# A change to a kernel

A Trainium2 kernel in Tile for eight cores. Each change is traced through the code before it is run; then its result is given, and at the end why.

## The reference

~~~python
import numpy as np
import jax
import jax.numpy as jnp
def _softmax(x, axis=-1):
    return jax.nn.softmax(x, axis=axis)
def _gelu(x):
    return jax.nn.gelu(x, approximate=True)
def _silu(x):
    return jax.nn.silu(x)
def _sigmoid(x):
    return jax.nn.sigmoid(x)
def _layernorm(x, axis=-1, eps=1e-05):
    m = jnp.mean(x, axis=axis, keepdims=True)
    v = jnp.var(x, axis=axis, keepdims=True)
    return (x - m) / jnp.sqrt(v + eps)
def _scatter_add(tgt, idx, src, axis=0):
    return tgt.at[idx].add(src)
def _segment_sum(src, seg, n):
    return jax.ops.segment_sum(src, seg, n)
kernel_name = 'mk_cond_resid_d1_seqx_r2_b8e4bc'
def setup_float32(seed: int=0):
    np.random.seed(seed)
    _w = jnp.asarray
    def _rec_inputs():
        import jax
        import jax.numpy as jnp
        _rk = jax.random.key(0)
        x = 7.22e-05 + 1 * jax.random.normal(jax.random.fold_in(_rk, 1), (128, 128, 512), jnp.float32)
        _lenS = 128 - jax.random.randint(jax.random.fold_in(_rk, 7), (128,), 0, max(1, 128 // 4) + 1, jnp.int32)
        _lenS2 = 128 - jax.random.randint(jax.random.fold_in(_rk, 8), (128,), 0, max(1, 128 // 4) + 1, jnp.int32)
        cond_8 = jax.random.uniform(jax.random.fold_in(_rk, 11), (128, 8), jnp.float32, 0.0, 0.999837)
        return (x, cond_8)
    x, cond_8 = _rec_inputs()
    def _L0_cond_setup():
        import jax, jax.numpy as jnp
        import numpy as np
        key = jax.random.key(0)
        k1, k2, k3, k4, k5 = jax.random.split(key, 5)
        B, N, T, O, G = (32, 128, 512, 512, 8)
        x = jax.random.normal(k1, (B, N, T), dtype=jnp.float32)
        y = jax.random.uniform(k2, (B, G), dtype=jnp.float32)
        weight = jax.random.normal(k3, (G, O, T), dtype=jnp.float32) * (1.0 / np.sqrt(T))
        mask = jax.random.uniform(k4, (O, T), dtype=jnp.float32)
        bias = jax.random.normal(k5, (O,), dtype=jnp.float32)
        return {'x': x, 'y': y, 'weight': weight, 'mask': mask, 'bias': bias}
    _L0_cond_all = _L0_cond_setup()
    _L0_cond_in = {k: v for k, v in _L0_cond_all.items() if k in ('weight', 'mask', 'bias')}
    del _L0_cond_all
    return {'x': x, 'cond_8': cond_8, 'L0_cond_weight': _L0_cond_in['weight'], 'L0_cond_mask': _L0_cond_in['mask'], 'L0_cond_bias': _L0_cond_in['bias']}
def reference_float32(x, cond_8, L0_cond_weight, L0_cond_mask, L0_cond_bias):
    import jax
    import jax.numpy as jnp
    def _L0_cond_ref(x, y, weight, mask, bias):
        import jax, jax.numpy as jnp
        import numpy as np
        masked_w = weight * mask[None, :, :]
        w_bot = jnp.einsum('bg,got->bot', y, masked_w)
        return jnp.einsum('bnt,bot->bno', x, w_bot) + bias
    x = x + _L0_cond_ref(x, cond_8, L0_cond_weight, L0_cond_mask, L0_cond_bias)
    return x
_drawn_inputs = setup_float32
def setup_float32(seed=0):
    import zlib
    import numpy as np
    out = dict(_drawn_inputs(seed))
    spreads = {}
    factors = {}
    for name, (base, spread) in spreads.items():
        noise = np.random.default_rng([zlib.crc32(name.encode()), seed]).standard_normal(out[name].shape)
        drawn = base * np.exp(spread * noise) if base else spread * noise
        out[name] = jnp.asarray(drawn.astype(out[name].dtype))
    for name, factor in factors.items():
        out[name] = (out[name] * factor).astype(out[name].dtype)
    return out
def setup_inputs():
    return {k: jnp.asarray(v).astype(jnp.bfloat16) for k, v in setup_float32(0).items()}
def reference(**inputs):
    out = reference_float32(**{k: v.astype(jnp.float32) for k, v in inputs.items()})
    return jax.tree.map(lambda v: v.astype(jnp.bfloat16), out)
~~~

## The kernel

This version passes the check below.

~~~python
import numpy as np
import ml_dtypes
from concourse import mybir
from concourse.libnrt import get_dma_mask_from_physical
from concourse.replica_groups import CoreAddress, logical_to_physical_core_id
BF = mybir.dt.bfloat16
F32 = mybir.dt.float32
MULT = mybir.AluOpType.mult
ADD = mybir.AluOpType.add
PE, ACT, DVE, POOL, SP = (
    mybir.EngineType.PE,
    mybir.EngineType.Activation,
    mybir.EngineType.DVE,
    mybir.EngineType.Pool,
    mybir.EngineType.SP,
)
def input_shard_spec():
    return {
        "x": (("core_a", "core_b", "hbm"), None, None),
        "cond_8": (("core_a", "core_b", "hbm"), None),
    }
def _phys(arm, rank):
    return logical_to_physical_core_id(arm.logical - arm.logical % 8 + rank, arm.node_id_4)
def _consts():
    c = np.zeros((128, 144), np.float32)
    c[:, :128] = np.eye(128)
    for p in range(128):
        c[p, 128 + p // 8] = 1.0
    return c.astype(ml_dtypes.bfloat16)
def kernel(tc, ins, outs):
    nc = tc.nc
    x, y, w = ins["x"], ins["cond_8"], ins["L0_cond_weight"]
    mask, bias, out = ins["L0_cond_mask"], ins["L0_cond_bias"], outs[0]
    cdram = nc.inline_tensor(_consts(), name="consts")
    with (
        tc.sbuf_pool(name="keep", bufs=1) as keep,
        tc.sbuf_pool(name="wbp", bufs=6) as wbp,
        tc.psum_pool(name="pf", bufs=4) as pf,
        tc.psum_pool(name="po", bufs=2) as po,
        tc.psum_pool(name="pt", bufs=2) as pt,
    ):
        recv = keep.tile([128, 7, 8, 1024], BF, name="recv")
        cst = keep.tile([128, 144], BF, name="cst")
        ysb = keep.tile([16, 8], BF, name="ysb")
        brow = keep.tile([1, 512], BF, name="brow")
        ones = keep.tile([1, 128], BF, name="ones")
        yrep = keep.tile([16, 16, 8], BF, name="yrep")
        ybd = keep.tile([128, 16, 16], BF, name="ybd")
        bsb = keep.tile([128, 512], BF, name="bsb")
        xs = [[keep.tile([128, 4, 256], BF, name=f"x{u}{h}") for h in range(2)] for u in range(4)]
        xt = [keep.tile([128, 4, 4, 128], BF, name=f"xt{u}") for u in range(4)]
        wq = [keep.tile([128, 8, 512], BF, name=f"w{q}") for q in range(4)]
        mt = [keep.tile([128, 4, 128], BF, name=f"mt{q}") for q in range(4)]
        ident, delta = cst[:, :128], cst[:, 128:144]
        mraw = xt[3][:].rearrange("p t b n -> p t (b n)")
        shared = [recv[:], wq[2][:], wq[3][:]]
        with (
            tc.manual_schedule(engines={PE, ACT, DVE, POOL, SP}),
            tc.collective(replica_groups=[list(range(8))], shared_outs=shared, sems=20) as cc,
        ):
            def load_x(u, b0=0, b1=4):
                for h in range(2):
                    nc.sync.dma_start(
                        out=xs[u][h][:, b0:b1, :],
                        in_=x[4 * u + b0 : 4 * u + b1, :, 256 * h : 256 * h + 256].rearrange("b n o -> n b o"),
                    )
            def load_m(h):
                nc.sync.dma_start(
                    out=mraw[:, 2 * h : 2 * h + 2, :],
                    in_=mask[256 * h : 256 * h + 256, :].rearrange("(s p) t -> p s t", p=128),
                )
            def load_w(q, c0=0, c1=8):
                nc.sync.dma_start(
                    out=wq[q][:, c0:c1, :].rearrange("p c t -> p (c t)"),
                    in_=w[:, 128 * q : 128 * q + 128, :].rearrange("g (j c) t -> j g c t", c=8)[:, :, c0:c1, :]
                    .rearrange("j g c t -> j g (c t)"),
                )
            def push(arm, out_ap, in_ap, sem):
                root = _phys(arm, 0)
                cc.remote_dma(
                    out_ap,
                    in_ap,
                    remote_sem=sem,
                    pid=CoreAddress.from_physical(root).pnc,
                    routing_id=arm.pa.rid,
                    dma_engine_mask=get_dma_mask_from_physical(arm.pa.phys, root),
                )
            def engines(arm, rank):
                return bin(get_dma_mask_from_physical(_phys(arm, rank), _phys(arm, 0))).count("1")
            def weights():
                return wbp.tile([128, 4, 4, 128], BF, name="wb")
            def bank():
                return pf.tile([128, 512], F32, name="fp")
            nc.gpsimd.memset(ones[:], 1.0)
            nc.sync.dma_start(out=cst[:], in_=cdram[:])
            load_w(0, 0, 4)
            nc.sync.dma_start(out=ysb[:], in_=y[:])
            load_m(0)
            nc.sync.dma_start(out=brow[:], in_=bias[:].unsqueeze(0))
            load_x(0, 0, 2)
            load_w(0, 4, 8)
            load_w(1, 0, 6)
            load_w(1, 6, 8)
            load_x(0, 2, 4)
            load_x(1)
            load_x(2)
            zero = weights()
            nc.vector.memset(zero[:, 0], 0.0)
            wp = bank()
            for _ in range(9):
                nc.tensor.matmul(
                    wp[:],
                    zero[:, 0, 0, :],
                    zero[:, 0].rearrange("p b o -> p (b o)"),
                    start=True,
                    stop=True,
                    skip_group_check=True,
                )
            yp = po.tile([128, 512], F32, name="op")
            nc.vector.tensor_copy(yrep[:], ysb[:].unsqueeze(1).to_broadcast([16, 16, 8]))
            nc.tensor.matmul(
                yp[:, :16], yrep[:].rearrange("b j g -> b (j g)"), ident[:16, :16], start=True, stop=True
            )
            nc.vector.tensor_tensor(
                out=ybd[:],
                in0=yp[:, :16].unsqueeze(2).to_broadcast([128, 16, 16]),
                in1=delta.unsqueeze(1).to_broadcast([128, 16, 16]),
                op=MULT,
            )
            def mask_t(h):
                p = pt.tile([128, 1024], BF, name="tp")
                for s in range(2):
                    for t in range(4):
                        nc.tensor.transpose(
                            p[:, (4 * s + t) * 128 : (4 * s + t) * 128 + 128],
                            mraw[:, 2 * h + s, 128 * t : 128 * t + 128],
                            ident,
                        )
                for s in range(2):
                    nc.scalar.copy(mt[2 * h + s][:].rearrange("p t o -> p (t o)"), p[:, 512 * s : 512 * s + 512])
            def bias_rows():
                p = po.tile([128, 512], F32, name="op")
                nc.tensor.matmul(p[:], ones[:], brow[:], start=True, stop=True)
                nc.vector.tensor_copy(bsb[:], p[:])
            def x_t(u, pairs=(0, 1)):
                for pair in pairs:
                    p = pt.tile([128, 1024], BF, name="tp")
                    for t in range(4):
                        for bb in range(2):
                            nc.tensor.transpose(
                                p[:, (2 * t + bb) * 128 : (2 * t + bb) * 128 + 128],
                                xs[u][t // 2][:, 2 * pair + bb, 128 * (t % 2) : 128 * (t % 2) + 128],
                                ident,
                            )
                    nc.scalar.copy(
                        xt[u][:, :, 2 * pair : 2 * pair + 2, :],
                        p[:].rearrange("p (t b n) -> p t b n", t=4, b=2),
                    )
            def add_bias(u, h, b0=0, b1=4):
                nc.gpsimd.tensor_tensor(
                    out=xs[u][h][:, b0:b1, :],
                    in0=xs[u][h][:, b0:b1, :],
                    in1=bsb[:, 256 * h : 256 * h + 256].unsqueeze(1).to_broadcast([128, b1 - b0, 256]),
                    op=ADD,
                )
            def form_mm(p, u, q, t, c0=0, c1=8):
                pv = p[:].rearrange("p (b j c) -> p c b j", b=4, c=8)
                for c in range(c0, c1):
                    nc.tensor.matmul(
                        pv[:, c],
                        wq[q][:, c, 128 * t : 128 * t + 128],
                        ybd[:, 4 * u : 4 * u + 4, :],
                        start=True,
                        stop=True,
                        skip_group_check=True,
                    )
            def form_out(p, wb, q, t, act, b0=0, b1=4):
                src = p[:].rearrange("p (b o) -> p b o", b=4)[:, b0:b1, :]
                dst = wb[:, t, b0:b1, :]
                msk = mt[q][:, t, :].unsqueeze(1).to_broadcast([128, b1 - b0, 128])
                if act:
                    nc.scalar.copy(dst, src)
                    src = dst
                nc.vector.tensor_tensor(out=dst, in0=src, in1=msk, op=MULT)
            def form(u, q, acts):
                wb = weights()
                for t in range(4):
                    p = bank()
                    form_mm(p, u, q, t)
                    form_out(p, wb, q, t, acts[t])
                return wb
            def main(u, q, wb, b0=0, b1=4):
                h, s = q // 2, q % 2
                p = po.tile([128, 512], F32, name="op")
                for b in range(b0, b1):
                    for t in range(4):
                        nc.tensor.matmul(
                            p[:, 128 * b : 128 * b + 128],
                            xt[u][:, t, b, :],
                            wb[:, t, b, :],
                            start=t == 0,
                            stop=t == 3,
                            skip_group_check=True,
                        )
                xv = xs[u][h][:, b0:b1, 128 * s : 128 * s + 128]
                pv = p[:].rearrange("p (b o) -> p b o", b=4)[:, b0:b1, :]
                nc.vector.tensor_tensor(out=xv, in0=pv, in1=xv, op=ADD)
            slots = {}
            def ship(u, h, b0=0, b1=4):
                i = len(slots)
                slots[i] = None
                k = 4 * h + u
                for arm in tc.SwitchCoreId([POOL, SP], n=128):
                    rank = arm.logical % 8
                    if rank:
                        push(
                            arm,
                            recv[:, rank - 1, k, 256 * b0 : 256 * b1],
                            xs[u][h][:, b0:b1, :].rearrange("n b o -> n (b o)"),
                            cc.sems[2 * i + (rank > 3)],
                        )
                        first = 3 if rank == 2 else 2
                        if i == 1:
                            nc.gpsimd.memset(xs[3][0][:1, 0, :1], 0.0)
                            load_x(3)
                            load_m(1)
                        elif i == 2:
                            nc.gpsimd.memset(wq[first][:1, 0, :1], 0.0)
                            load_w(first)
                        elif i == 3:
                            if rank < 3:
                                flat = wq[first][:].rearrange("p c t -> p (c t)")
                                push(arm, flat, flat, cc.sems[17 + rank])
                            nc.gpsimd.memset(wq[5 - first][:1, 0, :1], 0.0)
                            load_w(5 - first)
                    else:
                        if i == 0:
                            cc.wait_entry_barrier(synchronizes=shared)
                        if i == 3:
                            for r in (1, 2):
                                cc.wait_inc(cc.sems[17 + r], engines(arm, r), acquire=[wq[1 + r][:]])
                        for far, peers in enumerate((range(1, 4), range(4, 8))):
                            cc.wait_inc(
                                cc.sems[2 * i + far],
                                sum(engines(arm, r) for r in peers),
                                acquire=[recv[:, r - 1, k, 256 * b0 : 256 * b1] for r in peers],
                            )
                        for r in range(8):
                            if r == 0:
                                src = xs[u][h][:, b0:b1, :]
                            else:
                                src = recv[:, r - 1, k, 256 * b0 : 256 * b1].rearrange("n (b o) -> n b o", o=256)
                            first = 16 * r + 4 * u
                            nc.sync.dma_start(
                                out=out[first + b0 : first + b1, :, 256 * h : 256 * h + 256].rearrange("b n o -> n b o"),
                                in_=src,
                            )
                            if r == 0 and i == 0:
                                load_x(3)
                                load_m(1)
            mask_t(0)
            wa, wc = weights(), weights()
            ps = [bank() for _ in range(4)]
            for t in range(4):
                form_mm(ps[t], 0, 0, t, 0, 4)
            bias_rows()
            x_t(0, (0,))
            add_bias(0, 0, 0, 2)
            for t in range(4):
                form_mm(ps[t], 0, 0, t, 4, 8)
                form_out(ps[t], wa, 0, t, t % 2)
            ps = [bank() for _ in range(4)]
            for t in range(4):
                form_mm(ps[t], 0, 1, t, 0, 6)
            main(0, 0, wa, 0, 2)
            for t in range(4):
                form_mm(ps[t], 0, 1, t, 6, 8)
                form_out(ps[t], wc, 1, t, t % 2, 0, 2)
            main(0, 1, wc, 0, 2)
            ship(0, 0, 0, 2)
            x_t(0, (1,))
            add_bias(0, 0, 2, 4)
            for t in range(4):
                form_out(ps[t], wc, 1, t, t % 2, 2, 4)
            main(0, 0, wa, 2, 4)
            main(0, 1, wc, 2, 4)
            ship(0, 0, 2, 4)
            x_t(1)
            add_bias(1, 0)
            stages = [(u, 2 * h + s) for h, us in ((0, (1, 2, 3)), (1, (0, 1, 2, 3))) for u in us for s in range(2)]
            prev = None
            for u, q in stages:
                wb = form(u, q, (0, 1, 0, 1) if q < 2 else (1, 1, 0, 1))
                if q == 0 and u < 3:
                    if u == 2:
                        mask_t(1)
                    x_t(u + 1)
                    add_bias(u + 1, 0)
                if q == 1:
                    add_bias(u - 1, 1)
                if (u, q) == (0, 3):
                    add_bias(3, 1)
                if prev:
                    main(*prev)
                    if prev[1] % 2:
                        ship(prev[0], prev[1] // 2)
                prev = (u, q, wb)
            main(*prev)
            ship(3, 1)
~~~

## The check

Each version is built for the chip and then run in the instruction-level simulator with its race detector on. The run must end, and the outputs must be finite and agree with the reference within bounds. A version can fail by a data race, a semaphore race, a deadlock, NaN or inf, wrong values, a read of memory that it has not written, or a refusal by the build. The simulator fills memory that was never written with NaN and refuses most reads of bytes that still belong to an earlier tile. Tile gives a tile its slot at its first write; tiles of one tag take their slots in the order in which the code first writes them, while other ready work may be reordered; a deadlock over slots is found when the kernel is built. The race detector takes semaphore waits and drains, with what follows from them, as order. Queue order serves between TensorE's matmuls and transposes, except in the row-tile case below; on another engine it does not order a compute instruction's write after an earlier compute instruction's read, whatever the distance. It also counts as data races, when nothing orders them, two engines on one PSUM bank and 32-partition quadrant, reads included; two matmuls from different row tiles of one tiling mode into one bank and quadrant; and two Pool instructions in which different Q7 cores both read or both write the same 16 partitions, the cores being counted from each operand's start partition. A wait on an engine's compute instruction covers its earlier compute instructions. Most reads of SBUF or PSUM bytes last written under another tensor's name are refused, padding included.

## Change 1, to the kernel above

~~~diff
--- before.py
+++ after.py
@@ -174,32 +174,37 @@
                         stop=True,
                         skip_group_check=True,
                     )
-            def form_out(p, wb, q, t, act, b0=0, b1=4):
-                src = p[:].rearrange("p (b o) -> p b o", b=4)[:, b0:b1, :]
-                dst = wb[:, t, b0:b1, :]
-                msk = mt[q][:, t, :].unsqueeze(1).to_broadcast([128, b1 - b0, 128])
-                if act:
+            def form_out(ps, wb, q, b0=0, b1=4):
+                def parts(t):
+                    return (
+                        wb[:, t, b0:b1, :],
+                        ps[t][:].rearrange("p (b o) -> p b o", b=4)[:, b0:b1, :],
+                        mt[q][:, t, :].unsqueeze(1).to_broadcast([128, b1 - b0, 128]),
+                    )
+                for t in (1, 3):
+                    dst, src, _ = parts(t)
                     nc.scalar.copy(dst, src)
-                    src = dst
-                nc.vector.tensor_tensor(out=dst, in0=src, in1=msk, op=MULT)
-            def form(u, q, acts):
-                wb = weights()
-                for t in range(4):
-                    p = bank()
-                    form_mm(p, u, q, t)
-                    form_out(p, wb, q, t, acts[t])
-                return wb
+                for t in (0, 2):
+                    dst, src, msk = parts(t)
+                    nc.vector.tensor_tensor(out=dst, in0=src, in1=msk, op=MULT)
+            def form_end(wb, q, b0=0, b1=4):
+                nc.vector.tensor_tensor(
+                    out=wb[:, 1::2, b0:b1, :],
+                    in0=wb[:, 1::2, b0:b1, :],
+                    in1=mt[q][:, 1::2, :].unsqueeze(2).to_broadcast([128, 2, b1 - b0, 128]),
+                    op=MULT,
+                )
             def main(u, q, wb, b0=0, b1=4):
                 h, s = q // 2, q % 2
                 p = po.tile([128, 512], F32, name="op")
-                for b in range(b0, b1):
-                    for t in range(4):
+                for i, t in enumerate((0, 2, 1, 3)):
+                    for b in range(b0, b1):
                         nc.tensor.matmul(
                             p[:, 128 * b : 128 * b + 128],
                             xt[u][:, t, b, :],
                             wb[:, t, b, :],
-                            start=t == 0,
-                            stop=t == 3,
+                            start=i == 0,
+                            stop=i == 3,
                             skip_group_check=True,
                         )
                 xv = xs[u][h][:, b0:b1, 128 * s : 128 * s + 128]
@@ -268,20 +273,22 @@
             add_bias(0, 0, 0, 2)
             for t in range(4):
                 form_mm(ps[t], 0, 0, t, 4, 8)
-                form_out(ps[t], wa, 0, t, t % 2)
+            form_out(ps, wa, 0)
+            form_end(wa, 0)
             ps = [bank() for _ in range(4)]
             for t in range(4):
                 form_mm(ps[t], 0, 1, t, 0, 6)
-            main(0, 0, wa, 0, 2)
             for t in range(4):
                 form_mm(ps[t], 0, 1, t, 6, 8)
-                form_out(ps[t], wc, 1, t, t % 2, 0, 2)
+            form_out(ps, wc, 1, 0, 2)
+            form_end(wc, 1, 0, 2)
+            main(0, 0, wa, 0, 2)
+            x_t(0, (1,))
             main(0, 1, wc, 0, 2)
             ship(0, 0, 0, 2)
-            x_t(0, (1,))
             add_bias(0, 0, 2, 4)
-            for t in range(4):
-                form_out(ps[t], wc, 1, t, t % 2, 2, 4)
+            form_out(ps, wc, 1, 2, 4)
+            form_end(wc, 1, 2, 4)
             main(0, 0, wa, 2, 4)
             main(0, 1, wc, 2, 4)
             ship(0, 0, 2, 4)
@@ -290,7 +297,16 @@
             stages = [(u, 2 * h + s) for h, us in ((0, (1, 2, 3)), (1, (0, 1, 2, 3))) for u in us for s in range(2)]
             prev = None
             for u, q in stages:
-                wb = form(u, q, (0, 1, 0, 1) if q < 2 else (1, 1, 0, 1))
+                wb = weights()
+                ps = [bank() for _ in range(4)]
+                for t in range(4):
+                    form_mm(ps[t], u, q, t)
+                form_out(ps, wb, q)
+                if prev:
+                    main(*prev)
+                    if prev[1] % 2:
+                        ship(prev[0], prev[1] // 2)
+                form_end(wb, q)
                 if q == 0 and u < 3:
                     if u == 2:
                         mask_t(1)
@@ -300,10 +316,6 @@
                     add_bias(u - 1, 1)
                 if (u, q) == (0, 3):
                     add_bias(3, 1)
-                if prev:
-                    main(*prev)
-                    if prev[1] % 2:
-                        ship(prev[0], prev[1] // 2)
                 prev = (u, q, wb)
             main(*prev)
             ship(3, 1)
~~~

### Trace

1. The diff, hunk by hunk.
 - `form_out` now takes the list `ps` of four banks, does two ACT copies (t = 1, 3) into `wb`, then two DVE multiplies (t = 0, 2).
 - `form` is gone; `form_end` is new: one in-place DVE multiply over `wb[:, 1::2, b0:b1, :]` with `mt[q][:, 1::2, :]`.
 - `main`: loops swapped, t outer in the order 0, 2, 1, 3 and b inner; `start=i == 0`, `stop=i == 3`; same tag `op`, one PSUM bank.
 - Prologue: `form_out`/`form_end` after all four `form_mm`; `main(0, 0, wa, 0, 2)` and `x_t(0, (1,))` moved.
 - Stage loop: banks are taken four at a time; `main(*prev)` and `ship` move between `form_out` and `form_end`, ahead of `mask_t(1)`, `x_t(u + 1)` and the `add_bias` calls.

2. `form_out` operands. For t = 1 and 3, `nc.scalar.copy(dst, src)` reads fp32 PSUM and writes bf16 SBUF. For t = 0 and 2, DVE has one PSUM input and one SBUF input (`mt`). Each `ps[t]` is its own `pf` tile of 2 KiB, so ACT on banks 1 and 3 and DVE on banks 0 and 2 share no bank. Legal.

3. `form_end` shapes. With b0 = 0, b1 = 4 the output is [128, 2, 4, 128], `in0` the same, and `mt[q][:, 1::2, :]` is [128, 2, 128], unsqueezed to [128, 2, 1, 128] and broadcast to [128, 2, 4, 128]. Three free dimensions, all operands in SBUF starting at partition 0. Who writes t = 1 and 3 first? The ACT copies of `form_out` for the same b range, under the name `wb`. In the split call on `wc`, the first call covers b 0..1 and the second b 2..3, each copied before it is multiplied. No strip is multiplied twice or left without its mask.

4. Pool slots. `pf` has 4 banks: `wp`, then four for (0,0), four for (0,1), four per stage. Could `form_mm` wait for a bank whose release comes later on PE? The banks of (0,0) are released by `form_out(ps, wa, 0)`, written before the second `ps`. The banks of (0,1) are released by `form_out(ps, wc, 1, 2, 4)`, before the first stage. A stage's banks are released by its own `form_out`, which needs only PE's `form_mm` and `mt[q]`. `mt[2]` and `mt[3]` come from `mask_t(1)` in stage (2,0), before stage (0,2). `wbp` has 6 slots, with about two live at a time. No cycle.

5. Order of moved blocks. Does `main(*prev)` find finished weights? In stage k the `wb` of stage k-1 had its `form_end` in stage k-1. `xt`: `main(1, 0)` runs in stage (1,1), and `x_t(1)` precedes the loop; `main(2, 0)` runs in stage (2,1), and `x_t(2)` is in stage (1,0). `main(3, 0)` runs in stage (3,1), after `x_t(3)` in (2,0). The biases: `add_bias(0, 1)` at (1,1) precedes `main(0, 2)` at (0,3), and `add_bias(3, 1)` at (0,3) precedes `main(3, 2)`. All hold.

6. Ships. Slot i = 2 is now ahead of `mask_t(1)` in stage (2,0). Its source data is (1, h = 0), completed by `main(1, 1)` just before. `load_m(1)` and `load_x(3)` are in i = 0 or i = 1, both before the loop, so `mask_t(1)` still reads `mraw` before `x_t(3)` overwrites `xt[3]`. The numbering of `slots` follows the same sequence, (0,0,0:2), (0,0,2:4), (1,0), (2,0), ..., so semaphores 2i and 2i+1 keep their meaning. `load_w(first)` at i = 2 and the other at i = 3 (stage (3,0)) still precede stage (0,2). Prologue: `x_t(0, (1,))` reads `xs[0][*][:, 2:4]` before `add_bias(0, 0, 2, 4)` and before its `main`. Closed.

7. `main` on the accumulator bank. The swapped loop writes `p[:, 128 * b : 128 * b + 128]`, four column groups in one 2 KiB bank (512 fp32), on all four quadrants. The question: do the four `start` matmuls, now back to back, leave each other's partial sums able to accumulate? The Trainium skill's page on PSUM states that a `first_mm` matmul clears the written-bits of the whole 2 KiB bank on the quadrants it writes, whichever columns it covers, and that a later matmul without it overwrites where the bit is clear.
 By hand, b0 = 0, b1 = 4. i = 0, t = 0:
 - b = 0, start: all bits cleared, columns 0-127 written, their bits set.
 - b = 1, start: all bits cleared, including 0-127; only 128-255 set.
 - b = 2, start: only 256-383 set.
 - b = 3, start: only 384-511 set.
 i = 1, t = 2, no start:
 - b = 0: bits of 0-127 are clear, so the t = 2 product overwrites the t = 0 product and sets the bits.
 - b = 1 and b = 2: the same; their t = 0 partials are lost.
 - b = 3: bits set, so t = 2 is added.
 i = 2 and 3 (t = 1, 3): every bit is set, all add.
 Final: b = 0, 1, 2 hold t = 2 + 1 + 3; only b = 3 holds all four.

8. In the older order each b finished its four t before the next b's `start`, so clearing bits there cost nothing: data stay, nothing more accumulates. That protection is what the swap removes. For the half calls (0,2) and (2,4), b = 0 and b = 2 respectively lose t = 0, while the last b of each is right.

9. Does anything stop this earlier? `skip_group_check=True` is passed on these matmuls, so the group check is off. TensorE queue order serves between them, all in one row tile with K = 128. The lost data are finite products overwritten by finite products, and no unwritten word is read: each column gets a write at i = 0. So no NaN, no race and no refusal there.

10. Size of the error. The conditional term sums 512 inputs; with 8 uniform conditions, uniform masks and weights scaled by 1/sqrt(512), its spread is about 0.9. Losing t = 0 drops 128 of the 512 terms, an error spread of about 0.45 on outputs of spread near 1.7. In full calls that hits three batches of every four. bf16 rounding is two orders smaller.

11. Weighing. Slots, moves, shapes and ships in steps 2 to 6 close. The one fault is step 7, certain on every schedule because TensorE order is fixed: groups opened together in one bank clear each other's bits. The forecast is that the kernel builds, runs to its end and gives finite wrong values.

Verdict before the run: it gives wrong values (chance of passing: 3 in 100).

### Result

The version gave wrong values.

~~~text
AssertionError: relative error 2.391491e-01 > 2e-2
assert 0.23914911334402822 < 0.02
~~~

## Trying a fix

Step 7 found it: in `main`, `start=i == 0` lets each batch clear its neighbours' written-bits. Step 10's spreads, 0.45 lost on about 1.7 in about three batches of four, predict roughly 0.24, matching the message's 0.239149 against 2e-2. One start per bank, on `b0`, is needed.

~~~diff
--- before.py
+++ after.py
@@ -204,5 +204,5 @@
                             xt[u][:, t, b, :],
                             wb[:, t, b, :],
-                            start=i == 0,
+                            start=i == 0 and b == b0,
                             stop=i == 3,
                             skip_group_check=True,
~~~

The first matmul of each call, at t = 0 and b = b0, clears the bits of the whole bank. The other batches then overwrite at t = 0 and add at t = 2, 1 and 3, in half calls too. The t-outer order stays. The new risk is a matmul without start onto unwritten columns, which the simulator might treat as a read; it follows the written-bits, so this weighs little. No slot or count changes. Chance of passing: 90 in 100.

The patched version passed the check.

The run confirms that the outputs agree within bounds with one `start` per call; the patched version was not run on a chip. It also clears the forecast's worry about matmuls without `start` on unwritten columns. The patch cures the fault and gives up none of the change: the t order 0, 2, 1, 3 stays outermost. Zeroing `p` on DVE and dropping every `start` would be another mend, at the price of an extra write per call.

## Why change 1 failed

The deciding rule is in the Trainium skill (PSUM): `first_mm` clears the written-bits of the whole 2 KiB bank on the quadrants written, so groups open together there can have only one, on the first matmul issued. Before the change, each b finished its four products before the next `start`. A chip would be harmed too: the skill reports this overwrite as measured on trn2, with no error raised.

The trace in hindsight. The forecast was right, by the real cause. Steps 7 and 8 decided it and hold. Step 10's estimate is supported. The 14 full calls lose t = 0 for three b each and the four half calls for one, so 46 of 64 (u, q, b) blocks lack a quarter of the sum. With a conditional variance of 512 · 8 · (1/3)(1/3)/512 ≈ 0.89 and an output variance of about 2.89, that gives sqrt((46/64) · 0.22/2.89) ≈ 0.235, close to the reported error. The rounded figures quoted in the try, 0.45 on 1.7 in three batches of four, give about 0.23 rather than its 0.24. The patched version, which changed the `start` condition alone, passed; this agrees with steps 2 to 6 finding no race, deadlock or refusal. No step rested on a left-out line.

To carry over. When a change swaps loops around matmuls that share a PSUM bank and quadrant, list the `start` matmuls in issue order and check that no group that has already issued a product still has more to add when another group's `start` arrives, even on disjoint columns.
